# Row fetches of the edge loop: two semaphores per half, at most two gathers in flight

A Trainium2 kernel in raw Bass, reviewed for correctness before it was run.

## The reference

~~~python
import numpy as np
import jax
import jax.numpy as jnp
def _softmax(x, axis=-1):
    return jax.nn.softmax(x, axis=axis)
def _gelu(x):
    return jax.nn.gelu(x, approximate=True)
def _silu(x):
    return jax.nn.silu(x)
def _sigmoid(x):
    return jax.nn.sigmoid(x)
def _layernorm(x, axis=-1, eps=1e-05):
    m = jnp.mean(x, axis=axis, keepdims=True)
    v = jnp.var(x, axis=axis, keepdims=True)
    return (x - m) / jnp.sqrt(v + eps)
def _scatter_add(tgt, idx, src, axis=0):
    return tgt.at[idx].add(src)
def _segment_sum(src, seg, n):
    return jax.ops.segment_sum(src, seg, n)
kernel_name = 'mk_gnn_resnorm_d1_gnn_r32_fa42e3'
def setup_inputs(seed: int=0):
    np.random.seed(seed)
    _w = jnp.asarray
    def _rec_inputs():
        import jax
        import jax.numpy as jnp
        _gk = jax.random.key(seed)
        x = -0.000202 + 1 * jax.random.normal(jax.random.fold_in(_gk, 1), (3125, 64), jnp.float32)
        _s = jax.random.randint(jax.random.fold_in(_gk, 2), (50000,), 0, 3125, jnp.int32)
        _d = jax.random.randint(jax.random.fold_in(_gk, 3), (50000,), 0, 3125, jnp.int32)
        _loop = jnp.arange(3125, dtype=jnp.int32)
        src = jnp.concatenate([_s, _d, _loop])
        dst = jnp.concatenate([_d, _s, _loop])
        _o = jnp.argsort(dst, stable=True)
        src = src[_o]
        dst = dst[_o]
        edge_type_16 = jax.random.randint(jax.random.fold_in(_gk, 12), (103125,), 0, 16, jnp.int32)
        return (x, src, dst, edge_type_16)
    x, src, dst, edge_type_16 = _rec_inputs()
    def _L0_gnn_setup():
        import jax, jax.numpy as jnp
        import numpy as np
        N_NODES = 3125
        N_EDGES = 31250
        D_IN = 64
        D_OUT = 64
        N_RELS = 16
        key = jax.random.key(seed)
        k1, k2, k3, k4, k5 = jax.random.split(key, 5)
        feat = jax.random.normal(k1, (N_NODES, D_IN), dtype=jnp.float32)
        weight = jax.random.normal(k2, (N_RELS, D_IN, D_OUT), dtype=jnp.float32) * 0.05
        src = jax.random.randint(k3, (N_EDGES,), 0, N_NODES)
        dst = jax.random.randint(k4, (N_EDGES,), 0, N_NODES)
        etypes = jax.random.randint(k5, (N_EDGES,), 0, N_RELS)
        return {'feat': feat, 'weight': weight, 'src': src, 'dst': dst, 'etypes': etypes}
    _L0_gnn_all = _L0_gnn_setup()
    _L0_gnn_in = {k: v for k, v in _L0_gnn_all.items() if k in ('weight',)}
    del _L0_gnn_all
    return {'x': x, 'src': src, 'dst': dst, 'edge_type_16': edge_type_16, 'L0_gnn_weight': _L0_gnn_in['weight']}
def reference(x, src, dst, edge_type_16, L0_gnn_weight):
    import jax
    import jax.numpy as jnp
    def _L0_gnn_ref(feat, weight, src, dst, etypes):
        import jax, jax.numpy as jnp
        import numpy as np
        N_NODES = 3125
        N_EDGES = 31250
        D_IN = 64
        D_OUT = 64
        N_RELS = 16
        h = feat[src]
        n_rels = weight.shape[0]
        e, d_out = (h.shape[0], weight.shape[2])
        def step(m, rw):
            r, w_r = rw
            mask = jnp.where(etypes == r, 1.0, 0.0).astype(h.dtype)
            m = m + mask[:, None] * (h @ w_r)
            return (m, None)
        m0 = jnp.zeros((e, d_out), dtype=h.dtype)
        m, _ = jax.lax.scan(step, m0, (jnp.arange(n_rels), weight))
        out = jax.ops.segment_sum(m, dst, num_segments=feat.shape[0])
        return out
    x = _layernorm(x + _L0_gnn_ref(x, L0_gnn_weight, src, dst, edge_type_16), axis=-1)
    return x
_drawn_inputs = setup_inputs
def setup_inputs(seed=0):
    import zlib
    import numpy as np
    out = dict(_drawn_inputs(seed))
    spreads = {}
    factors = {}
    for name, (base, spread) in spreads.items():
        noise = np.random.default_rng([zlib.crc32(name.encode()), seed]).standard_normal(out[name].shape)
        drawn = base * np.exp(spread * noise) if base else spread * noise
        out[name] = jnp.asarray(drawn.astype(out[name].dtype))
    for name, factor in factors.items():
        out[name] = (out[name] * factor).astype(out[name].dtype)
    return out
~~~

## The kernel before

This version passed the check below.

Parts that the change does not touch are left out, as marked.

~~~python
import concourse.bass as bass
from concourse import mybir
from contextlib import ExitStack
def gnn_resnorm(nc, x, src, dst, etype, weight, out):
    f32, i32, f16, bf16 = mybir.dt.float32, mybir.dt.int32, mybir.dt.float16, mybir.dt.bfloat16
    u8, f8 = mybir.dt.uint8, mybir.dt.float8e4
    ALU, ACT, AX = mybir.AluOpType, mybir.ActivationFunctionType, mybir.AxisListType
    PE_ENG, DVE_ENG = mybir.EngineType.PE, mybir.EngineType.DVE
    N, D = x.shape
    R = weight.shape[0]
    E = src.shape[0]
    P = 128
    GT = 13
    OWN = (4, 4)
    LATE = GT - 3
    assert OWN == (4, 4)
    HALF = (0, 7, GT)
    TILES = -(-E // P)
    G = TILES // GT
    assert G * GT == TILES and G % 2 == 0
    LAST = G // 2 - 1
    ROW = GT * P
    REAL = E - (G - 1) * ROW
    PAD = ROW - REAL
    WIN = 7
    KEYS = WIN * R
    SPAN = 512 // R
    assert 4 * SPAN == P
    FAR = float(1 << 20)
    EPS = 1e-5
    NP = 125
    NB = N // NP
    assert NP * NB == N
    MID = N // 2
    OUTW = N + SPAN
    PW = 16
    SPLIT = 3
    RP = SPLIT + 1
    CUT = 3
    CUTW = [-(-n * P // (2 * CUT)) * 2 for n in OWN]
    OWNW = [CUT * w for w in CUTW]
    GAP = 2
    APICK = 8
    STEEP = 8.0
    NUDGE = 15.0 / 1024.0
    CODE = 8
    PICK = 2.0 ** -6
    assert CODE < NUDGE ** -0.5 < CODE + 0.5 and (STEEP - NUDGE) ** -0.5 < 0.5
    VPICK = NB - APICK
    XHALF = (0, 13, NB)
    XB = 4
    XT = -(-NB // XB)
    YCUT = (0, 8, 16, 21, NB)
    YT = len(YCUT) - 1
    YB = 8
    NQ = 112
    GQ = 48
    PARTS = ((0, NQ), (NQ, NP))
    RQ = R // 2
    x_parts = nc.dram_tensor("x_parts", [N, RP * D], bf16, kind="Internal").ap()
    ctx = ExitStack()
    with ctx:
        def sb(name, shape, dt=f32):
            return ctx.enter_context(nc.sbuf_tensor(name, shape, dt))
        def sem(name):
            return ctx.enter_context(nc.semaphore(name))
        def sem2(name):
            return [sem(f"{name}{u}") for u in range(2)]
        src_i = sb("src_i", [G, ROW], i32)
        dst_i = sb("dst_i", [G, ROW], i32)
        et_i = sb("et_i", [G, ROW], i32)
        far_i = sb("far_i", [1, PAD], i32)
        src_f = sb("src_f", [G, ROW])
        dst_f = sb("dst_f", [G, ROW])
# ... lines 75 to 86 left out
        par_row = sb("par_row", [1, G * PW], i32)
        any_far = sb("any_far", [1, 1], i32)
        idx = sb("idx", [P, TILES], i32)
        krel = sb("krel", [P, TILES])
        gidx = sb("gidx", [P, 2, GT], i32)
        ident = sb("ident", [P, P])
        ramp = sb("ramp", [P, WIN, R + GAP], bf16)
        node = sb("node", [NP, NB])
        zeros = sb("zeros", [P, 1024], bf16)
        w_pair = sb("w_pair", [2 * D, RQ, D])
        x_sb = sb("x_sb", [NP, NB, D])
        x_rest = sb("x_rest", [NP, NB, D])
        xp = sb("xp", [NP, NB, RP, D], bf16)
        outT = sb("outT", [D, OUTW])
        rows = sb("rows", [P, 2, GT, RP * D], bf16)
        onehot = sb("onehot", [P, 2, GT, KEYS], bf16)
        src_b = [sb(f"src_b{u}", [P, OWNW[u]], i32) for u in range(2)]
        src_h = [sb(f"src_h{u}", [NP, CUT, CUTW[u] + GAP], f16) for u in range(2)]
        pick_all = [sb(f"pick{u}", [P, VPICK * OWNW[u]], bf16) for u in range(2)]
        pick = [pick_all[u][0:NP, :].rearrange("p (b e) -> p b e", b=VPICK) for u in range(2)]
        code = [sb(f"code{u}", [NP, APICK, OWNW[u]], u8) for u in range(2)]
        node_off = sb("node_off", [NP, NB])
        one = sb("one", [NP, 1])
        aggT = sb("aggT", [2 * D, RQ, 2, 2 * SPAN])
        rel_rows = sb("rel_rows", [4 * SPAN, D])
        y, sq = x_sb, x_rest
        w_mean = sb("w_mean", [2 * D, RQ])
        x_mean = sb("x_mean", [NP, NB])
        sqsum = sb("sqsum", [NP, NB])
        var = sb("var", [NP, NB])
        std = sb("std", [NP, NB])
        rstd = sb("rstd", [NP, NB])
        g_dst_f = krel_f
        g_dst = sb("g_dst", [P, TILES])
        g_et = sb("g_et", [P, TILES])
        g_idx = sb("g_idx", [P, 1], i32)
        g_rows = sb("g_rows", [P, D])
        g_rowsT = sb("g_rowsT", [D, P])
        g_w = sb("g_w", [D, R, D])
        g_rel = sb("g_rel", [P, R])
        g_all = sb("g_all", [P, R, D])
        g_msg = sb("g_msg", [P, D])
        g_ramp = sb("g_ramp", [P, NB, NP])
        g_hot = pick_all[1][:, 0:2 * N].bitcast(f32).rearrange("p (b n) -> p b n", b=NB)
        agg = [ctx.enter_context(nc.psum_tensor(f"agg{u}", [P, 2, 512], f32)) for u in range(2)]
        rel = ctx.enter_context(nc.psum_tensor("rel", [P, 512], f32))
        own = [ctx.enter_context(nc.psum_tensor(f"own{h}", [P, 512], f32)) for h in range(3)]
        src_in, dst_in, et_in = sem("src_in"), sem("dst_in"), sem("et_in")
        far_set, w_in, x_in = sem("far_set"), sem("w_in"), sem2("x_in")
        ident_zero, const_set, zeros_set, node_set = sem("ident_zero"), sem("const_set"), sem("zeros_set"), sem("node_set")
        src_cast, srcT_done, idx_done = sem("src_cast"), sem("srcT_done"), sem("idx_done")
        high_done, rest_done, middle_done = sem("high_done"), sem("rest_done"), sem("middle_done")
        low_done, again_done, parts_out = sem("low_done"), sem2("again_done"), sem("parts_out")
        et_cast = sem("et_cast")
        prep = sem("prep")
        krel_cast, krelT_done, krel_done = sem("krel_cast"), sem("krelT_done"), sem("krel_done")
        par_set, par_in, any_set = sem("par_set"), sem("par_in"), sem("any_set")
        xT_done, xT_taken = sem("xT_done"), sem("xT_taken")
        gidx_ready, rows_in, late_in = sem2("gidx_ready"), sem2("rows_in"), sem2("late_in")
        first_in = sem("first_in")
        src_b_in, src_h_ready, pick_ready = sem2("src_b_in"), sem2("src_h_ready"), sem2("pick_ready")
        act_pick_ready = sem2("act_pick_ready")
        own_done, own_rows = sem2("own_done"), sem2("own_rows")
        onehot_ready, agg_ready, agg_copied = sem2("onehot_ready"), sem2("agg_ready"), sem2("agg_copied")
        rel_ready, rel_taken, relT_ready, rel_added = sem("rel_ready"), sem("rel_taken"), sem("relT_ready"), sem("rel_added")
        out_zeroed, w_centered, x_centered = sem("out_zeroed"), sem("w_centered"), sem("x_centered")
        table_loaded = sem("table_loaded")
        y_done, sq_done, sqsum_done = sem("y_done"), sem("sq_done"), sem("sqsum_done")
        var_done, std_done, rstd_done = sem("var_done"), sem("std_done"), sem("rstd_done")
        y_ready, out_done = sem("y_ready"), sem("out_done")
        g_prep, g_setT, g_set, g_w_in = sem("g_prep"), sem("g_setT"), sem("g_set"), sem("g_w_in")
        g_idx_ready, g_rows_in = sem("g_idx_ready"), sem("g_rows_in")
        g_T_done, g_T_taken, g_all_done, g_msg_ready = sem("g_T_done"), sem("g_T_taken"), sem("g_all_done"), sem("g_msg_ready")
        g_step, g_added, g_sum = sem("g_step"), sem("g_added"), sem("g_sum")
        g_w_centered = sem("g_w_centered")
        g_sumT, g_final = sem("g_sumT"), sem("g_final")
        block = ctx.enter_context(nc.Block())
        def tile_view(t):
            return t[:, :].rearrange("g (j e) -> g j e", e=P)
        def group_loop(eng, body, first=0, last=LAST + 1):
            assert LAST % 2 == 0
            for i in range(first, 2):
                body(i, i % 2 == 1)
            with eng.Fori(1, LAST // 2) as k:
                body(k * 2, False)
                body(k * 2 + 1, True)
            if last > LAST:
                body(LAST, False)
        def own_count(u, odd):
            return OWN[u]
        def own_turns(i, u):
            return i - u
        def has_own(i, u):
            return not (is_first(i) and u == 1)
        def first_own(i, u):
            return isinstance(i, int) and i == u
        def cut_width(u, odd):
            return CUTW[u]
        def own_slot(u, h):
            c = (h % 2) * 256
            return own[(2 * u + h // 2) % 3][:, c:c + SPLIT * D]
        def own_pair(k):
            return own[k % 3][:, :].rearrange("p (h c) -> p h c", h=2)
        def y_bank(n):
            bank = (own[0], own[1], own[2], rel)[n]
            k = YCUT[n + 1] - YCUT[n]
            return bank[0:NP, 0:k * D].rearrange("p (b d) -> p b d", d=D)
        def is_first(i):
            return isinstance(i, int) and i == 0
        def go_general(eng):
            eng.wait_ge(any_set, 1)
            v = nc.values_load_multi_w_load_instructions(any_far[0:1, 0:1], engines=[eng.engine], min_val=0, max_val=int(FAR),
                                                         skip_runtime_bounds_check_because="zero or FAR")[1][0]
            return eng.If(v > 0)
        def load_x(eng, n):
            b0, b1 = XHALF[n], XHALF[n + 1]
            for p0, p1 in PARTS:
                eng.dma_start(x_sb[p0:p1, b0:b1, :], x.rearrange("(p b) d -> p b d", b=NB)[p0:p1, b0:b1, :]).then_inc(x_in[n], 16)
        @block.sync
        def _(sp):
# ... lines 207 to 211 left out
            def row(a):
                return a[E - PAD:E].rearrange("(o e) -> o e", o=1)
            def spread_sources(i, u):
                if not first_own(i, u):
                    sp.wait_ge(src_h_ready[u], own_turns(i, u))
                a = src[bass.ds(i * (2 * ROW) + u * ROW, OWNW[u])]
                sp.dma_start(src_b[u][:, :], a.rearrange("(o e) -> o e", o=1).to_broadcast([P, OWNW[u]])).then_inc(src_b_in[u], 16)
            load_x(sp, 1)
            load(src_i, src, src_in, row(src))
            spread_sources(0, 0)
            load(dst_i, dst, dst_in, row(dst))
            sp.wait_ge(far_set, 1)
            load(et_i, etype, et_in, far_i[:, :])
            pv = x_parts.rearrange("(p b) d -> p b d", b=NB)
            for n in range(2):
                b0, b1 = XHALF[n], XHALF[n + 1]
                sp.wait_ge(high_done, n + 1)
                sp.wait_ge(middle_done, n + 1)
                sp.wait_ge(low_done, n + 1)
                sp.wait_ge(again_done[n], 1)
                for p0, p1 in PARTS:
                    sp.dma_start(pv[p0:p1, b0:b1, :], xp[p0:p1, b0:b1, :, :].rearrange("p b s d -> p b (s d)")).then_inc(parts_out, 16)
            def turn(i, odd):
                spread_sources(i, 0)
                spread_sources(i, 1)
            spread_sources(1, 0)
            spread_sources(1, 1)
            for q in range(2):
                sp.dma_start(w_pair[q * D:(q + 1) * D, :, :],
                             weight.rearrange("(q two) k d -> two k q d", two=2)[q]).then_inc(w_in, 16)
            sp.wait_ge(par_set, 3)
            sp.dma_start(par_row[:, :], par[:, :]).then_inc(par_in, 16)
            group_loop(sp, turn, first=2)
            with go_general(sp):
                sp.dma_start(g_w[:, :, :], weight.rearrange("r k d -> k r d")).then_inc(g_w_in, 16)
            for n in range(YT):
                b0, b1 = YCUT[n], YCUT[n + 1]
                sp.wait_ge(y_ready, n + 1)
                for p0, p1 in PARTS:
                    sp.dma_start(out.rearrange("(p b) d -> p b d", b=NB)[p0:p1, b0:b1, :], y[p0:p1, b0:b1, :]).then_inc(out_done, 16)
            sp.wait_ge(out_done, 32 * YT)
        @block.gpsimd
        def _(pool):
            pool.memset(far_i[:, :], -int(FAR)).then_inc(far_set, 1)
            pool.memset(ident[:, :], 0.0).then_inc(ident_zero, 1)
            pool.iota(ramp[:, :, 0:R], pattern=[[R, WIN], [1, R]], base=0, channel_multiplier=0,
                      allow_small_or_imprecise_dtypes=True).then_inc(const_set, 1)
            pool.wait_ge(ident_zero, 1)
            pool.affine_select(out=ident[:, :], in_=ident[:, :], compare_op=ALU.not_equal, fill=1.0,
                               base=0, pattern=[[-1, P]], channel_multiplier=1).then_inc(const_set, 1)
            pool.iota(node[:, :], pattern=[[1, NB]], base=-MID, channel_multiplier=NB,
                      allow_small_or_imprecise_dtypes=True).then_inc(node_set, 1)
            pool.memset(one[:, :], 1.0).then_inc(const_set, 1)
            pool.wait_ge(node_set, 1)
            pool.tensor_scalar(node_off[:, :], node[:, :], -STEEP, NUDGE, ALU.mult, ALU.add).then_inc(const_set, 1)
            pool.memset(zeros[:, :], 0.0).then_inc(zeros_set, 1)
            pool.memset(outT[:, :], 0.0).then_inc(out_zeroed, 1)
            pool.wait_ge(x_in[0], 32)
            pool.tensor_copy(xp[:, 0:XHALF[1], RP - 1, :], x_sb[:, 0:XHALF[1], :]).then_inc(again_done[0], 1)
            pool.wait_ge(parts_out, 64)
            def fetch(i, u, odd):
                if not is_first(i):
                    pool.wait_ge(agg_ready[u], i)
                pool.wait_ge(gidx_ready[u], i + 1)
                pool.nop(nofuse=True)
                if not has_own(i, u):
                    for j in range(OWN[u]):
                        pool.indirect_dma_start(
                            rows[:, u, j, :], None, x_parts,
                            bass.IndirectOffsetOnAxis(ap=gidx[:, u, j:j + 1], axis=0)).then_inc(first_in, 16)
                for j in range(OWN[u], GT):
                    pool.indirect_dma_start(
                        rows[:, u, j, :], None, x_parts,
                        bass.IndirectOffsetOnAxis(ap=gidx[:, u, j:j + 1], axis=0)).then_inc(rows_in[u] if j < LATE else late_in[u], 16)
            def turn(i, odd):
                fetch(i, 0, odd)
                fetch(i, 1, odd)
            group_loop(pool, turn)
            with go_general(pool):
                pool.iota(g_ramp[:, :, :], pattern=[[1, NB], [NB, NP]], base=0, channel_multiplier=0,
                          allow_small_or_imprecise_dtypes=True).then_inc(g_set, 1)
                with pool.Fori(0, TILES) as t:
                    pool.wait_ge(g_idx_ready, t + 1)
                    pool.nop(nofuse=True)
                    pool.indirect_dma_start(g_rows[:, :], None, x,
                                            bass.IndirectOffsetOnAxis(ap=g_idx[:, 0:1], axis=0)).then_inc(g_rows_in, 16)
        @block.scalar
        def _(act):
            load_x(act, 0)
            act.preload_act_table(ACT.Abs_reciprocal_sqrt)
            for n in range(2):
                b0, b1 = XHALF[n], XHALF[n + 1]
                act.wait_ge(x_in[n], 32)
                act.activation(xp[:, b0:b1, 0, :], x_sb[:, b0:b1, :], ACT.Copy).then_inc(high_done, 1)
            for n in range(2):
                b0, b1 = XHALF[n], XHALF[n + 1]
                act.wait_ge(rest_done, n + 1)
                act.activation(xp[:, b0:b1, 1, :], x_rest[:, b0:b1, :], ACT.Copy).then_inc(middle_done, 1)
            act.activation(xp[:, XHALF[1]:NB, RP - 1, :], x_sb[:, XHALF[1]:NB, :], ACT.Copy).then_inc(again_done[1], 1)
            def group_indices(i, u):
                if not is_first(i):
                    act.wait_ge(late_in[u], i * (16 * (GT - LATE)))
                act.activation(gidx[:, u, :], idx[:, bass.ds(i * (2 * GT) + u * GT, GT)], ACT.Copy).then_inc(gidx_ready[u], 1)
            def narrow_sources(i, u, odd):
                act.wait_ge(src_b_in[u], (own_turns(i, u) + 1) * 16)
                if not first_own(i, u):
                    act.wait_ge(pick_ready[u], own_turns(i, u) * VPICK)
                    act.wait_ge(act_pick_ready[u], own_turns(i, u))
                w = cut_width(u, odd)
                act.activation(src_h[u][:, :, 0:w], src_b[u][0:NP, 0:CUT * w].rearrange("p (c w) -> p c w", c=CUT), ACT.Copy, bias=-float(MID)).then_inc(src_h_ready[u], 1)
            def clear_agg(u):
                act.activation(agg[u][:, :, :], zeros[:, :].rearrange("p (h k) -> p h k", h=2), ACT.Copy).then_inc(agg_copied[u], 1)
            def take_agg(i, u):
                act.wait_ge(agg_ready[u], i + 1)
                if not is_first(i):
                    act.wait_ge(rel_ready, i)
                for q in range(2):
                    act.activation(aggT[q * D:(q + 1) * D, :, u, :],
                                   agg[u][q * D:(q + 1) * D, :, :].rearrange("d h (n r two) -> d r (h n) two", r=RQ, two=2)[:, :, :, q],
                                   ACT.Copy).then_inc(agg_copied[u], 1)
                act.wait_ge(agg_copied[u], i * 3 + 3)
                clear_agg(u)
            def act_picks(i, u, part, odd):
                if part == 0:
                    if not first_own(i, u):
                        act.wait_ge(own_done[u], own_turns(i, u) * 2)
                    act.wait_ge(src_h_ready[u], own_turns(i, u) + 1)
                w = cut_width(u, odd)
                for b in range(part * APICK // 4, (part + 1) * APICK // 4):
                    last = act.activation(code[u][:, b, 0:CUT * w].rearrange("p (c w) -> p c w", c=CUT), src_h[u][:, :, 0:w],
                                          ACT.Abs_reciprocal_sqrt, bias=node_off[:, VPICK + b:VPICK + b + 1], scale=STEEP)
                if part == 3:
                    last.then_inc(act_pick_ready[u], 1)
            def take_pair(i, u, k, odd):
                act.wait_ge(own_done[u], own_turns(i, u) * 2 + (k + 1))
                pair = own_pair(2 * u + k)
                n = min(2, own_count(u, odd) - 2 * k)
                act.activation(rows[:, u, 2 * k:2 * k + n, 0:SPLIT * D], pair[:, 0:n, 0:SPLIT * D], ACT.Copy, scale=1.0 / PICK).then_inc(own_rows[u], 1)
                act.activation(rows[:, u, 2 * k:2 * k + n, SPLIT * D:RP * D], pair[:, 0:n, 0:D], ACT.Copy, scale=1.0 / PICK).then_inc(own_rows[u], 1)
            def take_rel(i):
                act.wait_ge(rel_ready, i + 1)
                if not is_first(i):
                    act.wait_ge(relT_ready, i)
                act.activation(rel_rows[:, :], rel[:, 0:D], ACT.Copy).then_inc(rel_taken, 1)
            narrow_sources(0, 0, False)
            act.wait_ge(const_set, 4)
            act_picks(0, 0, 0, False)
            act.wait_ge(srcT_done, 1)
            iv = idx[:, :].rearrange("p (g j) -> p j g", j=GT)
            for n, (j0, j1) in enumerate(((0, 8), (8, GT))):
                act.activation(iv[:, j0:j1, :], own[n][:, 0:(j1 - j0) * G].rearrange("p (j g) -> p j g", g=G), ACT.Copy).then_inc(idx_done, 1)
            act.wait_ge(idx_done, 2)
            group_indices(0, 0)
            act_picks(0, 0, 1, False)
            group_indices(0, 1)
            act_picks(0, 0, 2, False)
            act_picks(0, 0, 3, False)
            act.wait_ge(et_in, 64)
            act.activation(et_f[:, :], et_i[:, :], ACT.Copy).then_inc(et_cast, 1)
            act.wait_ge(zeros_set, 1)
            clear_agg(0)
            narrow_sources(1, 0, True)
            act_picks(1, 0, 0, True)
            take_pair(0, 0, 0, False)
            act_picks(1, 0, 1, True)
            take_pair(0, 0, 1, False)
            act.wait_ge(krelT_done, 1)
# ... lines 379 to 382 left out
            clear_agg(1)
            def turn(i, odd, more=True):
                if more and not is_first(i):
                    narrow_sources(i + 1, 0, not odd)
                if not is_first(i):
                    take_agg(i - 1, 1)
                if more and not is_first(i):
                    act_picks(i + 1, 0, 0, not odd)
                if has_own(i, 1):
                    take_pair(i, 1, 0, odd)
                if more and not is_first(i):
                    act_picks(i + 1, 0, 1, not odd)
                if has_own(i, 1):
                    take_pair(i, 1, 1, odd)
                if more:
                    act_picks(i + 1, 0, 2, not odd)
                if not is_first(i):
                    take_rel(i - 1)
                if more:
# ... lines 402 to 418 left out
            with go_general(act):
                with act.Fori(0, TILES) as t:
                    act.wait_ge(g_step, t + 1)
                    act.activation(g_idx[:, :], idx[:, bass.ds(t, 1)], ACT.Copy).then_inc(g_idx_ready, 1)
                    act.wait_ge(g_T_done, t + 1)
                    act.activation(g_rowsT[:, :], rel[0:D, 0:P], ACT.Copy).then_inc(g_T_taken, 1)
# ... lines 425 to 436 left out
        def _(dve):
# ... lines 438 to 492 left out
            v.tensor_tensor(tile_view(krel_f), tile_view(key_f),
                            shift[:, :].rearrange("g (j o) -> g j o", o=1).to_broadcast([G, GT, P]), ALU.subtract).then_inc(krel_cast, 1)
            picks(1, 0, True)
            dve.wait_ge(krel_done, 2)
            def onehots(i, u):
                if not is_first(i):
                    dve.wait_ge(agg_ready[u], i)
                for j in range(GT):
                    last = v.tensor_scalar(onehot[:, u, j, :], ramp[:, :, 0:R],
                                           krel[:, bass.ds(i * (2 * GT) + (u * GT + j), 1)], None, ALU.is_equal)
                last.then_inc(onehot_ready[u], 1)
            def half_starts(i, u):
                return nc.values_load_multi_w_load_instructions(
                    par_row[0:1, bass.ds(i * (2 * PW) + (u * PW + GT), 2)], engines=[DVE_ENG], min_val=0, max_val=N - 1,
                    skip_runtime_bounds_check_because="a node index of the edge list")[1]
            def add_rel(i):
                at = [a for u in range(2) for a in half_starts(i, u)]
                dve.wait_ge(relT_ready, i + 1)
                for h in range(4):
                    if not (is_first(i) and h == 0):
                        dve.wait_ge(rel_added, i * 4 + h)
                    o = outT[:, bass.ds(at[h], SPAN)]
                    v.tensor_tensor(o, o, rel[0:D, D + h * SPAN:D + (h + 1) * SPAN], ALU.add).then_inc(rel_added, 1)
            onehots(0, 0)
# ... lines 517 to 534 left out
            dve.wait_ge(out_zeroed, 1)
            def turn(i, odd, more=True):
                if is_first(i):
                    pass
                elif more:
                    picks(i + 1, 0, not odd)
                else:
                    dve.wait_ge(again_done[0], 1)
                    dve.wait_ge(again_done[1], 1)
                    take_mean(x_sb, x_mean, x_centered, NB)
                if not is_first(i):
                    onehots(i, 1)
                if not is_first(i):
                    add_rel(i - 1)
                if more:
                    picks(i + 1, 1, not odd)
                    onehots(i + 1, 0)
                else:
                    add_x()
                    add_rel(i)
# ... lines 555 to 566 left out
            with go_general(dve):
# ... lines 568 to 585 left out
                with dve.Fori(0, TILES) as t:
                    dve.wait_ge(g_step, t + 1)
                    v.tensor_scalar(g_rel[:, :], ramp[:, 0, 0:R], g_et[:, bass.ds(t, 1)], None, ALU.is_equal).then_inc(g_msg_ready, 1)
                    v.tensor_scalar(g_hot[:, :, :], g_ramp[:, :, :], g_dst[:, bass.ds(t, 1)], None, ALU.is_equal).then_inc(g_msg_ready, 1)
                    dve.wait_ge(g_msg_ready, t * 5 + 1)
                    dve.wait_ge(g_all_done, t + 1)
# ... lines 592 to 607 left out
                    dve.wait_ge(g_sumT, n + 1)
                    o = ov[:, b0:b0 + k, :]
                    v.tensor_tensor(o, o, own[n % 3][0:D, 0:k * NP].rearrange("d (b p) -> d b p", p=NP), ALU.add).then_inc(g_final, 1)
            for n in range(YT):
                b0, b1 = YCUT[n], YCUT[n + 1]
                dve.wait_ge(sq_done, n + 1)
                v.tensor_reduce(sqsum[:, b0:b1], sq[:, b0:b1, :], AX.X, ALU.add).then_inc(sqsum_done, 1)
                dve.wait_ge(sqsum_done, n + 1)
                v.tensor_scalar(var[:, b0:b1], sqsum[:, b0:b1], 1.0 / D, EPS, ALU.mult, ALU.add).then_inc(var_done, 1)
                if n >= 1:
                    finish(n - 1)
            finish(YT - 1)
        @block.tensor
        def _(pe):
            def edge_transposes(a, banks, done):
                for j in range(GT):
                    last = nc.tensor.transpose(banks[j // 8][:, (j % 8) * G:(j % 8 + 1) * G],
                                               a[:, j * P:(j + 1) * P], ident[0:G, 0:G])
                last.then_inc(done, 1)
            pe.wait_ge(const_set, 4)
            pe.wait_ge(src_cast, 1)
            edge_transposes(src_f, own[0:2], srcT_done)
            def fetch_own(i, u, odd):
                if not is_first(i):
                    pe.wait_ge(pick_ready[u], (own_turns(i, u) + 1) * VPICK)
                    pe.wait_ge(act_pick_ready[u], own_turns(i, u) + 1)
                if not isinstance(i, int) or i > 1:
                    pe.wait_ge(own_rows[1], own_turns(i, 1) * 4)
                elif i == 1:
                    pe.wait_ge(own_rows[0], i * 4)
                def product(h, b):
                    hot = pick[u][:, b, h * P:(h + 1) * P] if b < VPICK else code[u][:, b - VPICK, h * P:(h + 1) * P].bitcast(f8)
                    return nc.tensor.matmul(own_slot(u, h), hot,
                                            xp[:, b, 0:SPLIT, :].rearrange("p s d -> p (s d)"), start=(b == 0), stop=(b == NB - 1))
                for h in range(own_count(u, odd)):
                    if u == 1 and h == 2:
                        pe.wait_ge(own_rows[0], (i + 1) * 4)
                    for b in range(NB):
                        if is_first(i) and h == 0 and b < VPICK:
                            pe.wait_ge(pick_ready[u], b + 1)
                        elif is_first(i) and h == 0 and b == VPICK:
                            pe.wait_ge(act_pick_ready[u], 1)
                        last = product(h, b)
                    if h == 1 or h == own_count(u, odd) - 1:
                        last.then_inc(own_done[u], 1)
            def window_starts(i, u):
                return nc.values_load_multi_w_load_instructions(
                    par_row[0:1, bass.ds(i * (2 * PW) + u * PW, GT)], engines=[PE_ENG], min_val=0, max_val=(SPAN - WIN) * R,
                    skip_runtime_bounds_check_because="clamped when it was worked out")[1]
            def aggregate(i, u, odd, at):
                pe.wait_ge(agg_copied[u], i * 3 + 1)
                pe.wait_ge(onehot_ready[u], i + 1)
                if has_own(i, u):
                    pe.wait_ge(own_rows[u], (own_turns(i, u) + 1) * 4)
                else:
                    pe.wait_ge(first_in, 16 * OWN[u])
                for j in range(GT):
                    if j == OWN[u]:
                        pe.wait_ge(rows_in[u], (i + 1) * (16 * (LATE - OWN[u])))
                    if j == LATE:
                        pe.wait_ge(late_in[u], (i + 1) * (16 * (GT - LATE)))
                    for s in range(SPLIT):
                        last = nc.tensor.matmul(
                            agg[u][:, int(j >= HALF[1]), bass.ds(at[j], KEYS)],
                            rows[:, u, j, s * D:(s + 2) * D], onehot[:, u, j, :],
                            start=(j in HALF and s == 0), stop=(j + 1 in HALF and s == SPLIT - 1), skip_group_check=True)
                last.then_inc(agg_ready[u], 1)
            def relate(i):
                for u in range(2):
                    pe.wait_ge(agg_copied[u], i * 3 + 3)
                if not is_first(i):
                    pe.wait_ge(rel_added, i * 4)
                for q in range(RQ):
                    last = nc.tensor.matmul(rel[:, 0:D], aggT[:, q, :, :].rearrange("d u n -> d (u n)"), w_pair[:, q, :], start=(q == 0), stop=(q == RQ - 1))
                last.then_inc(rel_ready, 1)
            def turn_rel(i):
                pe.wait_ge(rel_taken, i + 1)
                pe.nop(nofuse=True)
                nc.tensor.transpose(rel[0:D, D:D + P], rel_rows[:, :], ident[:, :]).then_inc(relT_ready, 1)
            pe.wait_ge(idx_done, 2)
            fetch_own(0, 0, False)
            pe.wait_ge(krel_cast, 1)
            edge_transposes(krel_f, (agg[1][:, 0, :], agg[1][:, 1, :]), krelT_done)
            def transpose_x(n0, n1):
                pe.wait_ge(x_centered, 2)
                for u in range(2):
                    pe.wait_ge(own_rows[u], (own_turns(LAST, u) + 1) * 4)
                for n in range(n0, n1):
                    if n >= 3:
                        pe.wait_ge(xT_taken, n - 2)
                    for b in range(n * XB, min((n + 1) * XB, NB)):
                        c = (b - n * XB) * NP
                        last = nc.tensor.transpose(own[n % 3][0:D, c:c + NP], x_sb[:, b, :], ident[0:NP, 0:NP])
                    last.then_inc(xT_done, 1)
            def turn(i, odd, more=True):
                if has_own(i, 1):
                    fetch_own(i, 1, odd)
                if is_first(i):
                    pe.wait_ge(par_in, 16)
                    aggregate(i, 0, odd, window_starts(i, 0))
                    fetch_own(i + 1, 0, not odd)
                    aggregate(i, 1, odd, window_starts(i, 1))
                    pe.wait_ge(w_centered, 2)
                    return
                relate(i - 1)
                aggregate(i, 0, odd, window_starts(i, 0))
                turn_rel(i - 1)
                if more:
                    fetch_own(i + 1, 0, not odd)
                else:
                    transpose_x(0, 3)
                aggregate(i, 1, odd, window_starts(i, 1))
                if not more:
                    transpose_x(3, XT)
                    relate(i)
                    turn_rel(i)
            group_loop(pe, turn, last=LAST)
            turn(LAST, False, more=False)
            with go_general(pe):
# ... lines 727 to 733 left out
                for n in range(4):
                    nc.tensor.matmul(agg[n // 2][:, n % 2, :], zeros[:, 0:P], zeros[:, 0:512], start=True, stop=False, skip_group_check=True)
                pe.wait_ge(g_set, 5)
                pe.wait_ge(g_w_centered, 2)
                with pe.Fori(0, TILES) as t:
                    pe.wait_ge(g_rows_in, (t + 1) * 16)
                    pe.nop(nofuse=True)
                    nc.tensor.transpose(rel[0:D, 0:P], g_rows[:, :], ident[:, :]).then_inc(g_T_done, 1)
                    pe.wait_ge(g_T_taken, t + 1)
                    pe.nop(nofuse=True)
                    for m in range(2):
                        last = nc.tensor.matmul(own[m][:, :], g_rowsT[:, :], g_w[:, m * (R // 2):(m + 1) * (R // 2), :], start=True, stop=True)
                    last.then_inc(g_all_done, 1)
                    pe.wait_ge(g_msg_ready, (t + 1) * 5)
                    for b in range(NB):
                        n, c = b // YB, (b % YB) * D
                        last = nc.tensor.matmul(agg[n // 2][0:NP, n % 2, c:c + D], g_hot[:, b, :], g_msg[:, :],
                                                start=False, stop=False, skip_group_check=True)
                    last.then_inc(g_step, 1)
                nc.tensor.matmul(rel[0:D, 0:D], zeros[:, 0:D], zeros[:, 0:D], start=True, stop=True).then_inc(g_added, 1)
                for n in range(XT):
                    pe.wait_ge(g_sum, -(-min((n + 1) * XB, NB) // YB))
# ... lines 756 to 769 left out
def kernel(x, src, dst, edge_type_16, L0_gnn_weight):
# ... lines 771 to 777 left out
    args = [nc.dram_tensor(k, v.shape, mb.dt.from_np(v.dtype), kind="ExternalInput").ap() for k, v in arrays.items()]
    out = nc.dram_tensor("out", arrays["in_x"].shape, mb.dt.float32, kind="ExternalOutput").ap()
    gnn_resnorm(nc, *args, out)
    return run_bass_kernel_spmd(nc, [arrays], core_ids=[0]).results[0]["out"]
~~~

## The change

The nine indirect row gathers per half of a turn used to be issued back to back, counted on `rows_in` and `late_in`. They now alternate between `even_in` and `odd_in`, and GpSimd waits before each gather until the one two places earlier has landed. That keeps at most two of these gathers in flight and gives each semaphore only one outstanding gather at a time. The consumers on TensorE and ScalarE wait for the matching counts on both semaphores.

~~~diff
--- before.py
+++ after.py
@@ -12,8 +12,9 @@
     P = 128
     GT = 13
     OWN = (4, 4)
     LATE = GT - 3
+    EVENS, ODDS = 5, 4
     assert OWN == (4, 4)
     HALF = (0, 7, GT)
     TILES = -(-E // P)
     G = TILES // GT
@@ -141,9 +142,9 @@
         prep = sem("prep")
         krel_cast, krelT_done, krel_done = sem("krel_cast"), sem("krelT_done"), sem("krel_done")
         par_set, par_in, any_set = sem("par_set"), sem("par_in"), sem("any_set")
         xT_done, xT_taken = sem("xT_done"), sem("xT_taken")
-        gidx_ready, rows_in, late_in = sem2("gidx_ready"), sem2("rows_in"), sem2("late_in")
+        gidx_ready, even_in, odd_in = sem2("gidx_ready"), sem2("even_in"), sem2("odd_in")
         first_in = sem("first_in")
         src_b_in, src_h_ready, pick_ready = sem2("src_b_in"), sem2("src_h_ready"), sem2("pick_ready")
         act_pick_ready = sem2("act_pick_ready")
         own_done, own_rows = sem2("own_done"), sem2("own_rows")
@@ -268,8 +269,24 @@
             pool.memset(outT[:, :], 0.0).then_inc(out_zeroed, 1)
             pool.wait_ge(x_in[0], 32)
             pool.tensor_copy(xp[:, 0:XHALF[1], RP - 1, :], x_sb[:, 0:XHALF[1], :]).then_inc(again_done[0], 1)
             pool.wait_ge(parts_out, 64)
+            def two_before_landed(i, u, k):
+                if k >= 2 and k % 2 == 0:
+                    pool.wait_ge(even_in[u], i * (16 * EVENS) + 16 * (k // 2))
+                elif k >= 2:
+                    pool.wait_ge(odd_in[u], i * (16 * ODDS) + 16 * (k // 2))
+                elif u == 1 and k == 0:
+                    pool.wait_ge(odd_in[0], (i + 1) * (16 * ODDS))
+                elif u == 1:
+                    pool.wait_ge(even_in[0], (i + 1) * (16 * EVENS))
+                elif is_first(i):
+                    return
+                elif k == 0:
+                    pool.wait_ge(odd_in[1], i * (16 * ODDS))
+                else:
+                    pool.wait_ge(even_in[1], i * (16 * EVENS))
+                pool.nop(nofuse=True)
             def fetch(i, u, odd):
                 if not is_first(i):
                     pool.wait_ge(agg_ready[u], i)
                 pool.wait_ge(gidx_ready[u], i + 1)
@@ -279,11 +296,12 @@
                         pool.indirect_dma_start(
                             rows[:, u, j, :], None, x_parts,
                             bass.IndirectOffsetOnAxis(ap=gidx[:, u, j:j + 1], axis=0)).then_inc(first_in, 16)
                 for j in range(OWN[u], GT):
+                    two_before_landed(i, u, j - OWN[u])
                     pool.indirect_dma_start(
                         rows[:, u, j, :], None, x_parts,
-                        bass.IndirectOffsetOnAxis(ap=gidx[:, u, j:j + 1], axis=0)).then_inc(rows_in[u] if j < LATE else late_in[u], 16)
+                        bass.IndirectOffsetOnAxis(ap=gidx[:, u, j:j + 1], axis=0)).then_inc(odd_in[u] if (j - OWN[u]) % 2 else even_in[u], 16)
             def turn(i, odd):
                 fetch(i, 0, odd)
                 fetch(i, 1, odd)
             group_loop(pool, turn)
@@ -309,9 +327,10 @@
                 act.activation(xp[:, b0:b1, 1, :], x_rest[:, b0:b1, :], ACT.Copy).then_inc(middle_done, 1)
             act.activation(xp[:, XHALF[1]:NB, RP - 1, :], x_sb[:, XHALF[1]:NB, :], ACT.Copy).then_inc(again_done[1], 1)
             def group_indices(i, u):
                 if not is_first(i):
-                    act.wait_ge(late_in[u], i * (16 * (GT - LATE)))
+                    act.wait_ge(even_in[u], i * (16 * EVENS))
+                    act.wait_ge(odd_in[u], i * (16 * ODDS))
                 act.activation(gidx[:, u, :], idx[:, bass.ds(i * (2 * GT) + u * GT, GT)], ACT.Copy).then_inc(gidx_ready[u], 1)
             def narrow_sources(i, u, odd):
                 act.wait_ge(src_b_in[u], (own_turns(i, u) + 1) * 16)
                 if not first_own(i, u):
@@ -662,11 +681,13 @@
                 else:
                     pe.wait_ge(first_in, 16 * OWN[u])
                 for j in range(GT):
                     if j == OWN[u]:
-                        pe.wait_ge(rows_in[u], (i + 1) * (16 * (LATE - OWN[u])))
+                        pe.wait_ge(even_in[u], i * (16 * EVENS) + 48)
+                        pe.wait_ge(odd_in[u], i * (16 * ODDS) + 48)
                     if j == LATE:
-                        pe.wait_ge(late_in[u], (i + 1) * (16 * (GT - LATE)))
+                        pe.wait_ge(even_in[u], (i + 1) * (16 * EVENS))
+                        pe.wait_ge(odd_in[u], (i + 1) * (16 * ODDS))
                     for s in range(SPLIT):
                         last = nc.tensor.matmul(
                             agg[u][:, int(j >= HALF[1]), bass.ds(at[j], KEYS)],
                             rows[:, u, j, s * D:(s + 2) * D], onehot[:, u, j, :],
~~~

## The check

The check is the build for the chip, then a run in the instruction-level simulator with its race detector on. The run must end, and the outputs must be finite and agree with the reference within bounds. The ways it can end:

A. it passes
B. a data race: two accesses to the same memory (SBUF, PSUM or DRAM) that nothing orders, a PSUM bank conflict among them
C. a semaphore race: a wait that different increments can meet, or an increment or clear that is not ordered with a wait and can change what the wait sees
D. deadlock or hang: instructions wait on each other for ever, whether the build finds the cycle, the simulator stops, or the run times out
E. NaN or inf turns up in an output or on the way
F. wrong values: finite, but they differ from the reference by more than the check allows
G. a read of memory that was never written or still holds another tile's data, or an access out of bounds
H. the build refuses the kernel: no space, an operand or instruction that the hardware rules do not allow, or a check of the builder such as low-precision accumulation
I. the chip stops the program with an error

## The review, before the run

**Sizes.** E = 103125 gives TILES = 806, G = 62 and LAST = 30. The gathers of one half are j = 4..12, so k = j - 4 runs 0..8. The even k are 0, 2, 4, 6, 8 (five) and the odd k are 1, 3, 5, 7 (four). `EVENS, ODDS = 5, 4` therefore matches the selection `odd_in[u] if (j - OWN[u]) % 2 else even_in[u]`. A trip adds 80 to `even_in[u]` and 64 to `odd_in[u]`.

**Throttle waits inside a half.** For even k >= 2 the wait is `i * (16 * EVENS) + 16 * (k // 2)`. At k=2 that is 80i+16 (k=0 landed), and at k=8 it is 80i+64 (k=0, 2, 4, 6 landed). For odd k, k=3 needs 64i+16 and k=7 needs 64i+48. Each names exactly the gather two places earlier, which GpSimd has already issued.

**Across halves.** At u=1, k=0 waits for `odd_in[0]` at 64(i+1), which is k=7 of u=0. Then k=1 waits for `even_in[0]` at 80(i+1), which is k=8. At u=0, i>0, k=0 and k=1 wait for `odd_in[1]` at 64i and `even_in[1]` at 80i, the last trip's tail. Trip 0 with u=0 returns early, since nothing precedes it.

**Semaphore ambiguity.** This is the place that deserves the least trust, because TensorE waits at partial DMA counts. TensorE waits for `i * (16 * EVENS) + 48` and `i * (16 * ODDS) + 48` before j=4. A partial count over several gathers in flight would be unsafe, as the Trainium skill's page on DMA bandwidth and descriptors says: a later transfer's early engine completions can fill an earlier one's count. Here k=6 is issued only after GpSimd has seen 80i+48, and k=7 only after 64i+48. So the 48 can come only from k=0,2,4 and k=1,3,5, which are j=4..9.

Across trips, k=0 of trip i+1 on `even_in[0]` follows the u=1, k=1 wait of trip i. On `even_in[1]` it follows the u=0, k=1 wait of trip i+1. The odd semaphores work the same way. Every increment is ordered after the previous one on its semaphore.

**`rows`, read after write.** j=4..9 are covered by the two waits at `j == OWN[u]`. j=10..12 (k=6,7,8) are covered by the full counts at `j == LATE`. The four extra gathers of trip 0, u=1 still use `first_in`, waited for at 64.

**`rows`, write after read.** `pool.wait_ge(agg_ready[u], i)` is unchanged and still precedes every refill.

**`gidx`.** ScalarE overwrites it in `group_indices` after `even_in[u]` reaches 80i and `odd_in[u]` reaches 64i, so all nine gathers of trip i-1 have landed. The old code waited only for the last three. The `first_in` gathers are issued earlier in the same GpSimd stream, as before.

**Deadlock.** Every new GpSimd wait is for a gather that GpSimd issued earlier, and a gather needs no other engine once issued. ScalarE's new wait includes k=8, the last gather of the half, as `late_in` did. No new cycle appears among GpSimd, ScalarE and TensorE.

**Loop trips.** `group_loop(pool, turn)` runs i = 0, 1, 2..29 and 30. The counts are linear in i, with no gap between the unrolled trips and the loop. The largest count is 31*80 = 2480, below the old `rows_in` total of 2976.

**Build.** Four semaphores replace four. Register expressions such as `i * 80 + 48` have the same form as the existing `i * 3 + 1`. The loop body gains about eleven distinct wait values shared by both halves, plus nops, which looks modest. Every visible use of `rows_in` and `late_in` has been replaced.

**Numerics, PSUM, layouts.** Data, matmul order, start and stop flags and banks are untouched. The throttle costs time but does not threaten the end of the run.

Chances: A 92%, B 2%, C 3%, D 1%, E 0%, F 0.5%, G 0.5%, H 1%, I 0%.

Forecast: A

## The result

The version passed the check. It also gave the right result on a Trainium2 chip.

## An earlier try

An earlier version of this change failed with a semaphore race:

~~~text
SemaphoreRace: Pool (I-179) waits for semaphore $133 rows_in0 >= 16, which can be met by Pool (I-173) (incremented it to 16) and also by Pool (I-177) (incremented it to 32): on hardware the wait may pass after either.
~~~

From that version to this one:

~~~diff
--- before.py
+++ after.py
@@ -7,18 +7,19 @@
     ALU, ACT, AX = mybir.AluOpType, mybir.ActivationFunctionType, mybir.AxisListType
     PE_ENG, DVE_ENG = mybir.EngineType.PE, mybir.EngineType.DVE
     N, D = x.shape
     R = weight.shape[0]
     E = src.shape[0]
     P = 128
     GT = 13
     OWN = (4, 4)
     LATE = GT - 3
+    EVENS, ODDS = 5, 4
     assert OWN == (4, 4)
     HALF = (0, 7, GT)
     TILES = -(-E // P)
     G = TILES // GT
     assert G * GT == TILES and G % 2 == 0
     LAST = G // 2 - 1
     ROW = GT * P
     REAL = E - (G - 1) * ROW
     PAD = ROW - REAL
@@ -136,19 +137,19 @@
         ident_zero, const_set, zeros_set, node_set = sem("ident_zero"), sem("const_set"), sem("zeros_set"), sem("node_set")
         src_cast, srcT_done, idx_done = sem("src_cast"), sem("srcT_done"), sem("idx_done")
         high_done, rest_done, middle_done = sem("high_done"), sem("rest_done"), sem("middle_done")
         low_done, again_done, parts_out = sem("low_done"), sem2("again_done"), sem("parts_out")
         et_cast = sem("et_cast")
         prep = sem("prep")
         krel_cast, krelT_done, krel_done = sem("krel_cast"), sem("krelT_done"), sem("krel_done")
         par_set, par_in, any_set = sem("par_set"), sem("par_in"), sem("any_set")
         xT_done, xT_taken = sem("xT_done"), sem("xT_taken")
-        gidx_ready, rows_in, late_in = sem2("gidx_ready"), sem2("rows_in"), sem2("late_in")
+        gidx_ready, even_in, odd_in = sem2("gidx_ready"), sem2("even_in"), sem2("odd_in")
         first_in = sem("first_in")
         src_b_in, src_h_ready, pick_ready = sem2("src_b_in"), sem2("src_h_ready"), sem2("pick_ready")
         act_pick_ready = sem2("act_pick_ready")
         own_done, own_rows = sem2("own_done"), sem2("own_rows")
         onehot_ready, agg_ready, agg_copied = sem2("onehot_ready"), sem2("agg_ready"), sem2("agg_copied")
         rel_ready, rel_taken, relT_ready, rel_added = sem("rel_ready"), sem("rel_taken"), sem("relT_ready"), sem("rel_added")
         out_zeroed, w_centered, x_centered = sem("out_zeroed"), sem("w_centered"), sem("x_centered")
         table_loaded = sem("table_loaded")
         y_done, sq_done, sqsum_done = sem("y_done"), sem("sq_done"), sem("sqsum_done")
@@ -263,41 +264,49 @@
                       allow_small_or_imprecise_dtypes=True).then_inc(node_set, 1)
             pool.memset(one[:, :], 1.0).then_inc(const_set, 1)
             pool.wait_ge(node_set, 1)
             pool.tensor_scalar(node_off[:, :], node[:, :], -STEEP, NUDGE, ALU.mult, ALU.add).then_inc(const_set, 1)
             pool.memset(zeros[:, :], 0.0).then_inc(zeros_set, 1)
             pool.memset(outT[:, :], 0.0).then_inc(out_zeroed, 1)
             pool.wait_ge(x_in[0], 32)
             pool.tensor_copy(xp[:, 0:XHALF[1], RP - 1, :], x_sb[:, 0:XHALF[1], :]).then_inc(again_done[0], 1)
             pool.wait_ge(parts_out, 64)
+            def two_before_landed(i, u, k):
+                if k >= 2 and k % 2 == 0:
+                    pool.wait_ge(even_in[u], i * (16 * EVENS) + 16 * (k // 2))
+                elif k >= 2:
+                    pool.wait_ge(odd_in[u], i * (16 * ODDS) + 16 * (k // 2))
+                elif u == 1 and k == 0:
+                    pool.wait_ge(odd_in[0], (i + 1) * (16 * ODDS))
+                elif u == 1:
+                    pool.wait_ge(even_in[0], (i + 1) * (16 * EVENS))
+                elif is_first(i):
+                    return
+                elif k == 0:
+                    pool.wait_ge(odd_in[1], i * (16 * ODDS))
+                else:
+                    pool.wait_ge(even_in[1], i * (16 * EVENS))
+                pool.nop(nofuse=True)
             def fetch(i, u, odd):
                 if not is_first(i):
                     pool.wait_ge(agg_ready[u], i)
                 pool.wait_ge(gidx_ready[u], i + 1)
                 pool.nop(nofuse=True)
                 if not has_own(i, u):
                     for j in range(OWN[u]):
                         pool.indirect_dma_start(
                             rows[:, u, j, :], None, x_parts,
                             bass.IndirectOffsetOnAxis(ap=gidx[:, u, j:j + 1], axis=0)).then_inc(first_in, 16)
                 for j in range(OWN[u], GT):
-                    if j == LATE + 2:
-                        pool.wait_ge(late_in[u], i * (16 * (GT - LATE)) + 16)
-                    elif j >= OWN[u] + 2:
-                        pool.wait_ge(rows_in[u], i * (16 * (LATE - OWN[u])) + 16 * (j - OWN[u] - 1))
-                    elif u == 1:
-                        pool.wait_ge(late_in[0], i * (16 * (GT - LATE)) + 16 * (j - OWN[u] + 2))
-                    elif not is_first(i):
-                        pool.wait_ge(late_in[1], i * (16 * (GT - LATE)) + 16 * (j - OWN[u] - 1))
-                    pool.nop(nofuse=True)
+                    two_before_landed(i, u, j - OWN[u])
                     pool.indirect_dma_start(
                         rows[:, u, j, :], None, x_parts,
-                        bass.IndirectOffsetOnAxis(ap=gidx[:, u, j:j + 1], axis=0)).then_inc(rows_in[u] if j < LATE else late_in[u], 16)
+                        bass.IndirectOffsetOnAxis(ap=gidx[:, u, j:j + 1], axis=0)).then_inc(odd_in[u] if (j - OWN[u]) % 2 else even_in[u], 16)
             def turn(i, odd):
                 fetch(i, 0, odd)
                 fetch(i, 1, odd)
             group_loop(pool, turn)
             with go_general(pool):
                 pool.iota(g_ramp[:, :, :], pattern=[[1, NB], [NB, NP]], base=0, channel_multiplier=0,
                           allow_small_or_imprecise_dtypes=True).then_inc(g_set, 1)
                 with pool.Fori(0, TILES) as t:
                     pool.wait_ge(g_idx_ready, t + 1)
@@ -313,19 +322,20 @@
                 act.wait_ge(x_in[n], 32)
                 act.activation(xp[:, b0:b1, 0, :], x_sb[:, b0:b1, :], ACT.Copy).then_inc(high_done, 1)
             for n in range(2):
                 b0, b1 = XHALF[n], XHALF[n + 1]
                 act.wait_ge(rest_done, n + 1)
                 act.activation(xp[:, b0:b1, 1, :], x_rest[:, b0:b1, :], ACT.Copy).then_inc(middle_done, 1)
             act.activation(xp[:, XHALF[1]:NB, RP - 1, :], x_sb[:, XHALF[1]:NB, :], ACT.Copy).then_inc(again_done[1], 1)
             def group_indices(i, u):
                 if not is_first(i):
-                    act.wait_ge(late_in[u], i * (16 * (GT - LATE)))
+                    act.wait_ge(even_in[u], i * (16 * EVENS))
+                    act.wait_ge(odd_in[u], i * (16 * ODDS))
                 act.activation(gidx[:, u, :], idx[:, bass.ds(i * (2 * GT) + u * GT, GT)], ACT.Copy).then_inc(gidx_ready[u], 1)
             def narrow_sources(i, u, odd):
                 act.wait_ge(src_b_in[u], (own_turns(i, u) + 1) * 16)
                 if not first_own(i, u):
                     act.wait_ge(pick_ready[u], own_turns(i, u) * VPICK)
                     act.wait_ge(act_pick_ready[u], own_turns(i, u))
                 w = cut_width(u, odd)
                 act.activation(src_h[u][:, :, 0:w], src_b[u][0:NP, 0:CUT * w].rearrange("p (c w) -> p c w", c=CUT), ACT.Copy, bias=-float(MID)).then_inc(src_h_ready[u], 1)
             def clear_agg(u):
@@ -666,21 +676,23 @@
             def aggregate(i, u, odd, at):
                 pe.wait_ge(agg_copied[u], i * 3 + 1)
                 pe.wait_ge(onehot_ready[u], i + 1)
                 if has_own(i, u):
                     pe.wait_ge(own_rows[u], (own_turns(i, u) + 1) * 4)
                 else:
                     pe.wait_ge(first_in, 16 * OWN[u])
                 for j in range(GT):
                     if j == OWN[u]:
-                        pe.wait_ge(rows_in[u], (i + 1) * (16 * (LATE - OWN[u])))
+                        pe.wait_ge(even_in[u], i * (16 * EVENS) + 48)
+                        pe.wait_ge(odd_in[u], i * (16 * ODDS) + 48)
                     if j == LATE:
-                        pe.wait_ge(late_in[u], (i + 1) * (16 * (GT - LATE)))
+                        pe.wait_ge(even_in[u], (i + 1) * (16 * EVENS))
+                        pe.wait_ge(odd_in[u], (i + 1) * (16 * ODDS))
                     for s in range(SPLIT):
                         last = nc.tensor.matmul(
                             agg[u][:, int(j >= HALF[1]), bass.ds(at[j], KEYS)],
                             rows[:, u, j, s * D:(s + 2) * D], onehot[:, u, j, :],
                             start=(j in HALF and s == 0), stop=(j + 1 in HALF and s == SPLIT - 1), skip_group_check=True)
                 last.then_inc(agg_ready[u], 1)
             def relate(i):
                 for u in range(2):
                     pe.wait_ge(agg_copied[u], i * 3 + 3)
~~~

## Why

The earlier try decides the main point. It had the same aim, a wait for the gather two places back, but counted on the old semaphores. In trip 0, half 0, j=4 and j=5 were issued with no wait between them and both incremented `rows_in[0]`, to 16 and 32. At j=6 the wait was `16 * (j - OWN[u] - 1)`, which is 16. The tool named that wait: `rows_in0 >= 16` could be met by the increment to 16 and also by the one to 32. With both gathers outstanding, the count did not say which had landed.

The passing version still has j=4 and j=5 outstanding together. What changed is `.then_inc(odd_in[u] if (j - OWN[u]) % 2 else even_in[u], 16)`, which puts them on different semaphores. At j=6 (k=2) GpSimd waits for `even_in[0]` at 16. Only k=0 has been issued on it, and k=2 is issued after the wait. Within a half, `i * (16 * EVENS) + 16 * (k // 2)` and its odd twin repeat this at every k from 2 to 8.

The partial waits on TensorE are the next risk. Before j=4, TensorE waits for `i * (16 * EVENS) + 48` and `i * (16 * ODDS) + 48`. Later gathers of the same half go on raising those semaphores, so the wait could have been ambiguous. It is not, because GpSimd issues k=6 only after it has seen 80i+48 itself, and k=7 only after 64i+48. The 48 therefore comes from k=0, 2, 4 and k=1, 3, 5, which are j=4..9. Without GpSimd's wait at k=6, k=4 and k=6 could be outstanding together on one semaphore, and TensorE's 48 would have the earlier try's fault. That slip was not run.

The trip counts rest on the split of nine gathers into five and four. `EVENS, ODDS = 5, 4` matches k=0..8, so one trip adds 80 and 64. With the two swapped, GpSimd's first wait from `two_before_landed` in half 1 of trip 0 would ask `odd_in[0]` for 80 when only 64 ever arrives before it, and the kernel would hang. That was not run either.

Between trips there is more than one guard. GpSimd waits for the tail of the preceding half in `two_before_landed`. Before refilling `rows[:, u]` it also waits with `pool.wait_ge(agg_ready[u], i)`. TensorE gives that increment only after waiting at `j == LATE` for both full counts. So the first gather of a trip cannot share its semaphore with a tail of the trip before, and it cannot overwrite rows that are still being read.

For `gidx`, `group_indices` now waits for 80i and 64i, so all nine of that half's gathers of the preceding trip on these two semaphores have landed before the indices are replaced.

No cycle arises from the new GpSimd waits. Each asks for a gather placed earlier in GpSimd's own stream.

The evidence does not show which of the overlapping guards between trips are needed one by one, nor whether the cap on gathers gains time. The cap also does not cover the four `first_in` gathers of trip 0, half 1, which are issued without the new waits.

## On a chip

The version also gave the right result on a Trainium2 chip, but a correct run cannot by itself show that a wait is unambiguous. The Trainium skill's page "DMA: Bandwidth & Descriptors" says that a DMA's completion reaches its semaphore in parts from up to 16 engines, and reports stale reads on trn2 where two DMAs in flight shared one semaphore. For that hazard the clean race detector and the issue order in the code carry the argument; nothing shown gives the speed on the chip.

## The review in hindsight

The forecast was right, and the deciding step was "k=6 is issued only after GpSimd has seen 80i+48, and k=7 only after 64i+48". It identifies the partial waits as the doubtful place and closes them with issue order. The earlier try failed on this kind of ambiguity, at a GpSimd wait with two gathers outstanding on one semaphore.

One closing line is short of its reason: "The `first_in` gathers are issued earlier in the same GpSimd stream, as before." Issue order on one queue does not by itself order completion, and the line does not say what makes those four gathers finish reading `gidx[:, 1, ...]` before ScalarE replaces it. "As before" holds for the gathers themselves, which the change leaves alone.

For the order of the semaphore increments between trips the review cites the throttle waits and leaves out a second guard. The `agg_ready` wait, backed by TensorE's full counts at `j == LATE`, gives the same order and would have made that step stronger.

## What to carry to other kernels

When a change adds a wait for part of a DMA count, list every DMA that may be outstanding on that semaphore at the wait. If there is more than one and the wait does not ask for all of them, the count does not say which has landed, unless each one it leaves out is issued only after the counted ones are seen to have landed. Alternating semaphores, with each next DMA on a semaphore issued only after the previous one is seen to have landed, makes each full step of 16 mean one transfer. Then check the waits on other engines at partial counts against that same issue order, and recount the increments per trip for each semaphore.
